# A change to a kernel

A Trainium2 kernel in raw Bass. Each change is traced through the code before it is run; then its result is given, and at the end why.

## The inputs

From the reference program:

~~~python
kernel_name = 'mk_seq_preln_d1_jaxref_r4_6a69b6'
~~~

The reference program's inputs, by name, type and shape:

~~~text
L0_attn_x: float32 [2, 1024, 512]
L0_attn_w_qkv: float32 [512, 1536]
L0_attn_w_out: float32 [512, 512]
L0_attn_decay_param: float32 [16]
L0_ffn_gate_w: float32 [512, 8]
L0_ffn_w_gate: float32 [8, 512, 352]
L0_ffn_w_up: float32 [8, 512, 352]
L0_ffn_w_down: float32 [8, 352, 512]
L0_ffn_sw_gate: float32 [512, 704]
L0_ffn_sw_up: float32 [512, 704]
L0_ffn_sw_down: float32 [704, 512]
~~~

## The kernel

This version passes the check below. Parts that the changes do not touch are left out, as marked.

~~~python
from contextlib import ExitStack
import concourse.bass as bass
from concourse import mybir
P = 128
F32 = mybir.dt.float32
F32R = mybir.dt.float32r
F16 = mybir.dt.float16
BF16 = mybir.dt.bfloat16
I32 = mybir.dt.int32
U32 = mybir.dt.uint32
ALU = mybir.AluOpType
ACT = mybir.ActivationFunctionType
# ... lines 13 to 19 stand in the diff
    B, S, D = x.shape
    T = B * S
    HEADS = decay.shape[0]
    DH = D // HEADS
    E, _, F = w_gate.shape
    KC = D // P
    NT = T // P
    BLK = 512
    TPB = BLK // P
    NB = T // BLK
    BPS = S // BLK
    HALVES = sw_gate.shape[1] // F
    assert HALVES == 2 and NT % 4 == 0 and D == BLK
    FC = (F + P - 1) // P
    FCOL = [P * c for c in range(FC - 1)] + [F - P]
    OVER = P * FC - F
    TOPK = 2
    JOBS = (TOPK * T - E) // P + E
    JOBS -= 1 if (TOPK * T + E * (P - 1)) // P < JOBS else 0
    JW = JOBS + JOBS % 2
# ... lines 40 to 42 left out
    with ExitStack() as ctx:
        def sb(name, shape, dt=F32, stack=ctx):
            return stack.enter_context(nc.sbuf_tensor(name, shape, dt))
        def psum(name, shape, dt=F32, stack=ctx):
            return stack.enter_context(nc.psum_tensor(name, shape, dt))
        def sem(name):
            return ctx.enter_context(nc.semaphore(name))
# ... lines 50 to 90 left out
        x2 = asb("x2", [P, 2, D])
        xn2 = asb("xn2", [P, 2, D])
# ... lines 93 to 95 left out
        msb = lambda name, shape, dt=F32: sb(name, shape, dt, moe)
        GU = KC * F
        DN = FC * D
        sg = msb("sg", [P, 2, GU])
# ... lines 100 to 110 stand in the diff
        hid_scale = msb("hid_scale", [P, SETS])
        y_scale = msb("y_scale", [P, SETS])
        wg = msb("wg", [P, E, GU])
        wu = msb("wu", [P, E, GU])
        wd = msb("wd", [P, E, DN])
        x_job = msb("x_job", [P, 2, D])
        xT = msb("xT", [P, 2, 2, KC, P], F16)
        silu = msb("silu", [P, F])
        hid = msb("hid", [P, F])
        hidT = msb("hidT", [P, 2, FC, P], F16)
        y_job = msb("y_job", [P, 2, D])
# ... lines 122 to 152 left out
        count = esb("count", [P, E, NT])
# ... lines 154 to 168 left out
        job_silu = msb("job_silu", [P, JW])
        job_hid = msb("job_hid", [P, JW])
        job_y = msb("job_y", [P, JW])
        idx_in = msb("idx_in", [P, 2], I32)
        idx_out = msb("idx_out", [P, 2], I32)
        moe.close()
        pa = ExitStack()
        turn = psum("turn", [P, KC, P], stack=pa)
        RING = 5
        ring = [psum(f"ring{i}", [P, BLK], stack=pa) for i in range(RING)]
        ps_den = psum("ps_den", [P, BLK], stack=pa)
        ps_gate = psum("ps_gate", [P, NT, 4 * E], stack=pa)
        pa.close()
# ... lines 182 to 197 stand in the diff
        blocks = range(NB)
        chunks = range(KC)
        ps_rank, ps_acc = ps_rt[:, 0:2 * P], ps_rt[:, 2 * P:2 * P + 2 * JW]
# ... lines 201 to 213 stand in the diff
        k_item = lambda n, c: items[(n, c, "k")]
        q_item = lambda n, c: items[(n, c, "q")]
        v_item = lambda n, c: items[(n, c, "v")]
        release = []
# ... lines 218 to 228 left out
        def _(pe):
            def split_product(ps, pairs):
# ... lines 231 to 233 left out
                for i, (a, b) in enumerate(steps):
                    ins = pe.matmul(ps, a, b, start=(i == 0), stop=(i == len(steps) - 1))
# ... lines 236 to 240 left out
            def turn_x1(t):
# ... lines 242 to 244 left out
                for k in chunks:
                    ins = pe.transpose(turn[:, k, :], xn[:, k * P:(k + 1) * P], ident[:, :])
                ins.then_inc(s["turned1"], 1)
# ... lines 248 to 257 left out
            def sum_heads(n, c):
                i = n * KC + c
                pe.wait_ge(s["qk_s"], i + 1)
                if n and c == 0:
                    pe.wait_ge(s["den_max"], n)
# ... lines 263 to 279 left out
            def turn_x2(t):
# ... lines 281 to 283 left out
                for k in chunks:
                    ins = pe.transpose(turn[:, k, :], xn2[:, t % 2, k * P:(k + 1) * P], ident[:, :])
                ins.then_inc(s["turned2"], 1)
            def gate(t):
# ... lines 288 to 290 left out
                for k in chunks:
                    ins = pe.matmul(ps_gate[:, t, 0:E], xn2T[:, k, :], gw[:, k, :], start=(k == 0),
                                    stop=(k == KC - 1))
                ins.then_inc(s["gate_mm"], 1)
# ... lines 295 to 300 left out
            for n in blocks:
# ... lines 302 to 313 left out
                pe.wait_ge(s["lo1"], (n + 1) * TPB)
# ... lines 315 to 344 left out
            sum_heads(NB - 1, KC - 1)
            for j in range(TPB):
                if j:
                    gate((NB - 2) * TPB + j - 1)
                turn_x2((NB - 2) * TPB + j)
            gate((NB - 1) * TPB - 1)
# ... lines 351 to 359 stand in the diff
                    pe.wait_ge(s["xT_s"], t)
                for k in chunks:
                    ins = pe.transpose(turn_x[:, k, :], x_job[:, b, k * P:(k + 1) * P], ident[:, :])
                ins.then_inc(s["turned_x"], 1)
            def turn_tile(t, b, first=False):
                turn_job(t, b, "xin", t, first)
            def turn_gathered(r, b):
                turn_job(NT + r, b, "gin", r)
            def product(ps, a, w, n, start, stop):
                steps = [(i, j, k) for k in range(n) for i, j in ((0, 0), (0, 1), (1, 0))]
                for q, (i, j, k) in enumerate(steps):
# ... lines 371 to 393 stand in the diff
                ins = product(ps_y[:, :], [hidT[:, h] for h in range(2)], w, FC, start, stop)
                if stop:
                    ins.then_inc(s["y_mm"], 1)
            halfword = lambda w, j, n, at, m: w.bitcast(F16)[:, j * n + at:j * n + at + m]
            def shared_gu(w, half):
                def chunk(j, k):
                    at = (k % 2) * HALVES * F + half * F
                    return halfword(w[:, k // 2, :], j, GU, at, F)
                return chunk
            def shared_unit(half):
                return shared_gu(sg, half), shared_gu(su, half)
            def shared_down(half):
                return lambda j, c: halfword(sd[:, half, :], j, DN, c * D, D)
            def routed_unit(r):
                e = pe.value_load(job_e[0:1, bass.ds(r, 1)], min_val=0, max_val=E - 1)
                return (lambda j, k: wg16[:, e, j * GU + k * F:j * GU + (k + 1) * F],
                        lambda j, k: wu16[:, e, j * GU + k * F:j * GU + (k + 1) * F])
            def rank_tokens():
                pe.wait_ge(s["picked_s"], 1)
                flat = picked[:, :, :].rearrange("p t e -> p (t e)")
                pe.matmul(ps_rank[:, 0:P], tri[:, :], flat, start=True, stop=True).then_inc(s["route_mm"], 1)
                pe.matmul(ps_rank[:, P:2 * P], ones[:, :], flat, start=True, stop=True).then_inc(s["route_mm"], 1)
            def table_product(m, b, start=False, stop=False):
# ... lines 417 to 492 stand in the diff
            job_step(JOBS - 3, 0)
            job_step(JOBS - 2, 1, ahead=1)
            job_step(JOBS - 1, 0, ahead=0)
        @block.sync
        def _(sp):
# ... lines 498 to 518 left out
            for c in chunks:
                if c == 0:
                    sp.wait_ge(s["w_lo"], KC)
                sp.dma_start(w_raw[:, 0:D], w_out[c * P:(c + 1) * P, :]).then_inc(s["w_out_in"], 16)
                sp.wait_ge(s["w_lo"], KC + c + 1)
            sp.dma_start(gw[:, :, :], gate_w.rearrange("(k p) e -> p k e", p=P)).then_inc(s["gw_in"], 16)
# ... lines 525 to 535 left out
            for n in range(NB + 1):
# ... lines 537 to 539 left out
                if n == NB:
                    sp.wait_ge(s["q_mm"], NB * KC)
                    for dst, src in shared:
                        sp.dma_start(dst, src).then_inc(s["shared_in"], 16)
# ... lines 544 to 555 left out
            for q in range(2):
                sp.wait_ge(s[f"yo{q}"], 16 * ((NT + JOBS - 1 - q) // 2 + 1))
        @block.gpsimd
        def _(pool):
            step = [0]
            def const(ins):
                step[0] += 1
                ins.then_inc(s["cst_a"], 1)
# ... lines 564 to 575 left out
            def rstd_of(mv, ve, rs, gate, value, got, done):
                pool.wait_ge(s[gate], value)
                pool.tensor_scalar(ve, mv, LN_EPS, None, ALU.add).then_inc(s[got], 1)
# ... lines 579 to 597 left out
            for n in range(NB + 2):
                for t in (2, 3):
                    if n >= 2:
                        rstd_2((n - 2) * TPB + t)
                if n + 1 < NB:
                    for t in range(TPB):
                        rstd_1((n + 1) * TPB + t)
                for t in (0, 1):
                    if 1 <= n <= NB:
# ... lines 607 to 621 stand in the diff
            const(pool.memset(zeros[:, :], 0.0))
            for ap in (out, xn2_d):
                for a in range(8):
                    pool.dma_start(ap[T:ROWS, a * (D // 8):(a + 1) * (D // 8)], zeros[:, :])\
# ... lines 626 to 631 left out
            for ap, pat, b0, mult in ((iota_e, [[1, E]], 0, 0), (iota_j, [[1, JW]], 0, 0),
                                      (iota_p, [[1, P]], 0, 0), (token_1, [[0, TOPK], [P, NT]], 1, 1),
# ... lines 634 to 643 left out
            def gather(r, b, first=False):
                if not first:
                    pool.wait_ge(s[f"gin{b}"], 8 * (r - b))
                pool.tensor_copy(idx_in[:, b:b + 1], job_tok[:, bass.ds(r, 1)]).then_inc(s["idxg_s"], 1)
# ... lines 648 to 651 left out
                pool.indirect_dma_start(x_job[:, b, :], None, xn2_d[:, :],
                                        bass.IndirectOffsetOnAxis(idx_in[:, b:b + 1], 0))\
                    .then_inc(s[f"gin{b}"], 16)
            def scatter(r, b):
                pool.wait_ge(s[f"yo{1 - b}"], 16 * (NT // 2) + 8 * (r + b))
                pool.tensor_copy(idx_out[:, b:b + 1], job_tok[:, bass.ds(r, 1)]).then_inc(s["idxs_s"], 1)
                seen, ready = pool.to_reg(r + 1), pool.to_reg(NT + r + 1)
                pool.wait_ge(s["x2_out0"], 8 * NT)
                pool.wait_ge(s["idxs_s"], seen)
                pool.wait_ge(s["y_s"], ready)
                pool.indirect_dma_start(out[:, :], bass.IndirectOffsetOnAxis(idx_out[:, b:b + 1], 0),
# ... lines 663 to 671 stand in the diff
            for r in range(AHEAD):
                gather(r, r % 2, first=r < 2)
                if r < AHEAD - 1:
                    add_shared(NT - AHEAD + 1 + r)
            with pool.Fori(0, (JOBS - AHEAD) // 2) as i:
# ... lines 677 to 679 left out
            gather(JOBS - 1, 0)
            for r in range(JOBS - AHEAD - 1, JOBS):
                scatter(r, r % 2)
        @block.scalar
        def _(act):
            act.wait_ge(s["dec_in"], 16 * (P // DH))
            act.activation(dec[:, :], dec[:, :], ACT.Exp, scale=-1.0).then_inc(s["dec_e"], 1)
            def hi_x(t):
                act.wait_ge(s["turned1"], t + 1)
                if t >= 2 * TPB:
                    act.wait_ge(s["q_mm"], KC * (t // TPB - 1))
                n, j = t // TPB, t % TPB
                act.copy(xnT_h[:, n % 2, :, j * P:(j + 1) * P], turn[:, :, :]).then_inc(s["hi1"], 1)
            def hi_w(k):
# ... lines 694 to 696 left out
                else:
                    act.wait_ge(s["w_out_in"], 16 * (k - KC + 1))
                    act.copy(wo_h[:, k - KC, :], w_raw[:, 0:D]).then_inc(s["w_hi"], 1)
            def phi_parts(n, c, which):
                i = n * KC + c
                item = k_item if which == 0 else q_item
                act.wait_ge(s["k_mm" if which == 0 else "q_mm"], i + 1)
# ... lines 704 to 709 left out
            def hi_a(n, c):
                i = n * KC + c
                act.wait_ge(s["a_s"], i + 1)
                if n:
                    act.wait_ge(s["out_mm"], n * TPB)
# ... lines 715 to 730 left out
            for n in blocks:
# ... lines 732 to 745 left out
                for j in range(TPB):
                    if n + 1 < NB:
                        hi_x((n + 1) * TPB + j)
# ... lines 749 to 752 left out
                phi_parts(n, 3, 0)
                phi_parts(n, 3, 1)
            for t in range((NB - 2) * TPB, (NB - 1) * TPB):
# ... lines 756 to 762 stand in the diff
                    act.wait_ge(s["over_0"], 1)
                elif x < E and kind == 0:
# ... lines 765 to 773 stand in the diff
                if m:
                    act.wait_ge(s["split_s"], m)
                n = w.shape[1]
                act.activation(planes_of(n)[:, 0, :], w, ACT.Copy, scale=scale[:, x, kind:kind + 1])\
                    .then_inc(s["upper_s"], 1)
# ... lines 779 to 789 stand in the diff
            def move_y(t, b, first=False):
                act.wait_ge(s["y_mm"], t + 1)
                if not first:
                    act.wait_ge(s[f"yo{b}"], 8 * (t - b))
                act.activation(y_job[:, b, :], ps_y[:, :], ACT.Copy, scale=y_scale[:, E:E + 1])\
                    .then_inc(s["y_s"], 1)
            def load_job_x(t, b, first=False):
# ... lines 797 to 825 stand in the diff
                    if t + 3 < NT:
                        load_job_x(t + 3, (t + 3) % 2)
                else:
                    if t == NT - 1:
                        upper_xT(NT + 1, 1)
# ... lines 831 to 842 stand in the diff
            with act.Fori(0, (JOBS - 3) // 2) as i:
                job_step(2 * i, 0)
                job_step(2 * i + 1, 1)
            job_step(JOBS - 3, 0)
            job_step(JOBS - 2, 1, ahead=1)
            job_step(JOBS - 1, 0, ahead=0)
        @block.vector
        def _(dve):
            loc = [0]
            def link(ins):
                loc[0] += 1
                ins.then_inc(s["d_route"], 1)
                dve.wait_ge(s["d_route"], loc[0])
            dve.wait_ge(s["dec_e"], 1)
            dve.tensor_scalar(dec[:, :], dec[:, :], 1.0, None, ALU.add).then_inc(s["dec_1"], 1)
# ... lines 858 to 867 left out
            def norm_x(t):
# ... lines 869 to 873 left out
                dve.tensor_scalar(xn[:, :], x_in[:, b, :], mean_var[:, b, 0:1], rstd[:, b:b + 1],
                                  ALU.subtract, ALU.mult).then_inc(s["xn1"], 1)
# ... lines 876 to 881 left out
            def lo_w(k):
# ... lines 883 to 886 left out
                else:
                    dve.tensor_tensor(wo_l[:, k - KC, :], w_raw[:, 0:D], wo_h[:, k - KC, :].bitcast(F32),
                                      ALU.subtract).then_inc(s["w_lo"], 1)
            def states(n, c):
# ... lines 891 to 897 left out
                dve.scalar_tensor_tensor(out=phi_k[:, :], in0=exp_z[:, 0, :], scalar=1.0, in1=relu_z[:, 0, :],
                                         op0=ALU.min, op1=ALU.add).then_inc(s["phik_s"], 1)
# ... lines 900 to 906 left out
                dve.tensor_tensor_scan(run_k[:, :], dcol, phi_k[:, :], 0.0 if start else carry[:, 0, c:c + 1],
                                       ALU.mult, ALU.add).then_inc(s["sk_s"], 1)
                dve.wait_ge(s["kv_s"], i + 1)
                dve.tensor_tensor_scan(run_kv[:, :], dcol, kv[:, :], 0.0 if start else carry[:, 1, c:c + 1],
                                       ALU.mult, ALU.add).then_inc(s["skv_s"], 1)
            def query(n, c):
                i = n * KC + c
                dve.wait_ge(s["q_act"], i + 1)
                dve.scalar_tensor_tensor(out=phi_q[:, :], in0=exp_z[:, 1, :], scalar=1.0, in1=relu_z[:, 1, :],
                                         op0=ALU.min, op1=ALU.add).then_inc(s["phiq_s"], 1)
# ... lines 917 to 921 left out
                dve.tensor_tensor(qk[:, c % 2, :], phi_q[:, :], run_k[:, :], ALU.mult).then_inc(s["qk_s"], 1)
# ... lines 923 to 927 left out
                dve.tensor_tensor(num[:, n % 2, c, :], phi_q[:, :], run_kv[:, :], ALU.mult).then_inc(s["num_s"], 1)
            def denominators(n):
# ... lines 930 to 932 left out
                dve.tensor_scalar(den[:, :], ps_den[0:HEADS, :], DEN_EPS, None, ALU.max).then_inc(s["den_max"], 1)
                dve.wait_ge(s["den_max"], n + 1)
# ... lines 935 to 937 left out
            def divide(n):
                for c in chunks:
# ... lines 940 to 943 left out
                    dve.tensor_tensor(a, a, ring[items[(n, c, "ex")] % RING][:, :], ALU.mult).then_inc(s["a_s"], 1)
            def lo_a(n):
                for c in chunks:
                    i = n * KC + c
                    dve.wait_ge(s["ah_s"], i + 1)
                    if n:
                        dve.wait_ge(s["out_mm"], n * TPB)
                    dve.tensor_tensor(at_l[:, c, :], num[:, n % 2, c, :], at_h[:, c, :].bitcast(F32), ALU.subtract)\
                        .then_inc(s["al_s"], 1)
            def residual(t):
# ... lines 954 to 959 left out
                n, j = t // TPB, t % TPB
                dve.tensor_tensor(x2[:, b, :], ring[items[(n, j, "out")] % RING][:, :], x_res[:, b, :], ALU.add)\
# ... lines 962 to 966 left out
            def norm_2(t):
                b = t % 2
                dve.wait_ge(s["var2"], t + 1)
                dve.wait_ge(s["rstd2_s"], t + 1)
                if t >= 2:
                    dve.wait_ge(s[f"xn2_out{b}"], 16 * (t // 2))
# ... lines 973 to 978 stand in the diff
            lo_w(0)
            lo_x(0)
            norm_x(1)
# ... lines 982 to 1034 left out
            t = (NB - 2) * TPB
# ... lines 1036 to 1038 left out
            denominators(NB - 1)
            divide(NB - 1)
            lo_a(NB - 1)
            t += TPB
            residual(t)
# ... lines 1044 to 1050 stand in the diff
            dve.wait_ge(s["logit_s"], 1)
            wide = lambda ap: ap.unsqueeze(2).broadcast_to([P, NT, E])
            def softmax_in():
                link(dve.tensor_reduce(row_a[:, :], logits[:, :, :], AX_X, ALU.max))
                dve.tensor_tensor(tab_a[:, :, :], logits[:, :, :], wide(row_a[:, :]), ALU.subtract)\
                    .then_inc(s["rt_exp_in"], 1)
            def softmax_out():
                dve.wait_ge(s["rt_exp"], 1)
                link(dve.tensor_reduce(row_a[:, :], tab_a[:, :, :], AX_X, ALU.add))
                link(dve.reciprocal(row_b[:, :], row_a[:, :]))
                link(dve.tensor_tensor(score[:, :, :], tab_a[:, :, :], wide(row_b[:, :]), ALU.mult))
            def best_two():
                for t in range(NT):
                    ins = dve.max(top[:, t, :], score[:, t, :])
                link(ins)
            def best_experts():
                for t in range(NT):
                    ins = dve.max_index(top_i[:, t, :], top[:, t, :], score[:, t, :])
                link(ins)
            def picks():
# ... lines 1071 to 1074 left out
                for k in range(TOPK):
                    ins = dve.tensor_tensor(pick[:, k], wide(top_f[:, k, :]), over_t, ALU.is_equal)
                link(ins)
                dve.tensor_tensor(picked[:, :, :], pick[:, 0], pick[:, 1], ALU.add).then_inc(s["picked_s"], 1)
            def first_slots():
                dve.wait_ge(s["route_mm"], 2)
# ... lines 1081 to 1113 left out
            def one_hots(m, b):
                at = bass.ds(m, 1)
                dve.wait_ge(s["route_mm"], m + 1)
                dve.tensor_scalar(hot_p[:, b, :], iota_p[:, :], slot_p[:, at], None, ALU.is_equal)
                dve.tensor_scalar(hot_j[:, b, 0, :], iota_j[:, :], slot_j[:, at], token_m[:, at],
                                  ALU.is_equal, ALU.mult)
                dve.tensor_scalar(hot_j[:, b, 1, :], iota_j[:, :], slot_j[:, at], weight_m[:, at],
                                  ALU.is_equal, ALU.mult).then_inc(s["hot_s"], 1)
            def tables():
                dve.wait_ge(s["route_mm"], 2 + TOPK * NT)
                link(dve.tensor_copy(job_tok1[:, :], ps_acc[:, 0:JW]))
                link(dve.tensor_copy(job_w[:, :], ps_acc[:, JW:2 * JW]))
                link(dve.tensor_scalar(job_pad[:, :], job_tok1[:, :], 0.0, spare[:, 0:1], ALU.is_equal, ALU.mult))
# ... lines 1127 to 1162 stand in the diff
                                       job_ec[:, :].unsqueeze(2).broadcast_to([P, JW, E]), ALU.is_equal))
                for out_ap, values in ((job_silu, silu_scale), (job_hid, hid_scale), (job_y, y_scale)):
                    link(dve.tensor_tensor(past[:, :, :], job_is[:, :, :],
                                           values[:, 0:E].unsqueeze(1).broadcast_to([P, JW, E]), ALU.mult))
                    link(dve.tensor_reduce(out_ap[:, :], past[:, :, :], AX_X, ALU.add))
                dve.tensor_tensor(job_y[:, :], job_y[:, :], job_w[:, :], ALU.mult).then_inc(s["tables_s"], 1)
                dve.wait_ge(s["tables_s"], 2)
            def rest_xT(t, b):
# ... lines 1171 to 1182 stand in the diff
                dve.tensor_tensor(hidT[:, 1], turn_h[:, 0:FC, :], hidT[:, 0], ALU.subtract).then_inc(s["hidT_s"], 1)
            def weigh_y(r, b):
                t = NT + r
                dve.wait_ge(s["y_mm"], t + 1)
# ... lines 1187 to 1215 stand in the diff
                if SPLIT_UNIT <= u < SPLIT_UNIT + 3 * E:
                    split(SHARED_PIECES + u - SPLIT_UNIT)
                if u in routing:
                    routing[u]()
                if FIRST_TABLE <= t <= LAST_TABLE:
                    for j in range(2):
                        one_hots(4 * (t - FIRST_TABLE) + 2 * half + j, j)
# ... lines 1223 to 1229 stand in the diff
            with dve.Fori(0, (JOBS - 3) // 2) as i:
                job_step(2 * i, 0)
                job_step(2 * i + 1, 1)
            job_step(JOBS - 3, 0)
            job_step(JOBS - 2, 1, ahead=1)
            job_step(JOBS - 1, 0, ahead=0)
_INS = ['L0_attn_x', 'L0_attn_w_qkv', 'L0_attn_w_out', 'L0_attn_decay_param', 'L0_ffn_gate_w', 'L0_ffn_w_gate',
        'L0_ffn_w_up', 'L0_ffn_w_down', 'L0_ffn_sw_gate', 'L0_ffn_sw_up', 'L0_ffn_sw_down']
def kernel(**inputs):
# ... lines 1239 to 1248 left out
    B, S, D = inputs['L0_attn_x'].shape
# ... lines 1250 to 1253 left out
~~~

## The check

Each version is built for the chip and then run in the instruction-level simulator with its race detector on. The run must end, and the outputs must be finite and agree with the reference within bounds. A version can fail by a data race, a semaphore race, a deadlock, NaN or inf, wrong values, a read of memory that it has not written, or a refusal by the build. The simulator fills memory that was never written with NaN and refuses most reads of bytes that still belong to an earlier tile. The race detector takes semaphore waits and drains, with what follows from them, as order. Queue order serves between TensorE's matmuls and transposes, except in the row-tile case below; on another engine it does not order a compute instruction's write after an earlier compute instruction's read, whatever the distance. It also counts as data races, when nothing orders them, two engines on one PSUM bank and 32-partition quadrant, reads included; two matmuls from different row tiles of one tiling mode into one bank and quadrant; and two Pool instructions in which different Q7 cores both read or both write the same 16 partitions, the cores being counted from each operand's start partition. A wait on an engine's compute instruction covers its earlier compute instructions. Most reads of SBUF or PSUM bytes last written under another tensor's name are refused, padding included.

## Change 1, to the kernel above

~~~diff
--- before.py
+++ after.py
@@ -13,7 +13,7 @@
 AX_X = mybir.AxisListType.X
 LN_EPS = 1e-5
 DEN_EPS = 1e-6
-HID_SCALE = 2.0 ** -33
+HID_SCALE = 2.0 ** -23
 LN_SCALE = 2.0 ** 11
 def preln_decay_attention_moe(nc, x, w_qkv, w_out, decay, gate_w, w_gate, w_up, w_down,
                               sw_gate, sw_up, sw_down, out):
@@ -100,11 +100,11 @@
         su = msb("su", [P, 2, GU])
         sd = msb("sd", [P, HALVES, DN])
         planes = msb("planes", [P, 2, DN], F16)
-        junk = msb("junk", [P, DN], BF16)
         SETS = E + 1
-        mag = msb("mag", [P, SETS, 3, 2])
-        mag_all = msb("mag_all", [P, SETS, 3, 2])
-        mag_max = msb("mag_max", [P, SETS, 3])
+        squares = msb("squares", [P, DN], BF16)
+        ones_h = msb("ones_h", [P, P], BF16)
+        col_max = msb("col_max", [P, SETS, 3])
+        half_exp = msb("half_exp", [P, SETS, 3], I32)
         scale = msb("scale", [P, SETS, 3])
         unscale = msb("unscale", [P, SETS, 3])
         silu_scale = msb("silu_scale", [P, SETS])
@@ -182,16 +182,17 @@
         pm = ExitStack()
         turn_x = psum("turn_x", [P, KC, P], stack=pm)
         turn_h = psum("turn_h", [P, 4, P], stack=pm)
-        ps_g = [psum(f"ps_g{i}", [P, 512], stack=pm) for i in range(2)]
-        ps_u = [psum(f"ps_u{i}", [P, 512], stack=pm) for i in range(2)]
+        ps_g = psum("ps_g", [P, 512], stack=pm)
+        ps_u = psum("ps_u", [P, 512], stack=pm)
         ps_y = psum("ps_y", [P, D], stack=pm)
         ps_rt = psum("ps_rt", [P, 512], stack=pm)
+        ps_norm = psum("ps_norm", [P, 512], stack=pm)
         pm.close()
         names = """w_in w_out_in w_hi w_lo consts dec_in dec_e dec_1 dec_ok gw_in xl0 xl1 stat1 var1 veps1 rstd1
             xn1 turned1 hi1 lo1 k_mm v_mm q_mm k_act q_act phik_s kv_s sk_s skv_s carry_s phiq_s qk_s num_s
             den_mm den_max rden_s ex_mm a_s ah_s al_s out_mm xr0 xr1 x2_s stat2 var2 veps2 rstd2_s xn2_s
             turned2 xn2T_s gate_mm logit_s x2_out0 x2_out1 xn2_out0 xn2_out1 pad_out cst_a cst_b
-            shared_in over_0 w0 w1 w2 w3 w4 w5 w6 w7 mag_s mag_all_s set_s upper_s split_s abs_s d_set d_route rt_exp rt_exp_in picked_s hot_s route_mm tables_s
+            shared_in over_0 w0 w1 w2 w3 w4 w5 w6 w7 square_s norm_mm max_s set_s upper_s split_s abs_s d_set d_route rt_exp rt_exp_in picked_s hot_s route_mm tables_s
             xin0 xin1 gin0 gin1 turned_x xTh_s xT_s g_mm u_mm silu_s hid_s turned_h hidTh_s hidT_s y_mm y_s idxg_s idxs_s yo0 yo1""".split()
         s = {n: sem(n) for n in names}
         block = ctx.enter_context(nc.Block())
@@ -201,13 +202,14 @@
         SHARED_DMAS = 2 + 2 * HALVES
         FIRST_TABLE = 4
         LAST_TABLE = FIRST_TABLE + TOPK * NT // 4 - 1
-        assert JOBS % 2 == 1 and FIRST_TABLE % 2 == 0 and LAST_TABLE % 2 == 1 and LAST_TABLE < NT - 3
+        assert JOBS % 2 == 1 and LAST_TABLE < NT - 2
         pieces = [(E, kind, h, w[:, h]) for kind, w in enumerate((sg, su, sd)) for h in range(2)]
         SHARED_PIECES = len(pieces)
         pieces += [(e, kind, 0, w[:, e]) for e in range(E) for kind, w in enumerate((wg, wu, wd))]
         SPLIT_UNIT = 6
-        MAG_UNIT = 1
-        assert SPLIT_UNIT + 3 * E <= HALVES * NT - 1
+        NORM_UNIT = 1
+        assert SPLIT_UNIT >= NORM_UNIT + 5 and SPLIT_UNIT + 3 * E <= HALVES * NT - 1
+        norm_unit = lambda u: SHARED_PIECES + u - NORM_UNIT if NORM_UNIT <= u < NORM_UNIT + 3 * E else None
         def planes_of(n):
             return planes[:, :, :].rearrange("p a n -> p (a n)")[:, 0:2 * n].rearrange("p (a n) -> p a n", a=2)
         items = {}
@@ -351,9 +353,26 @@
             expand(NB - 1)
             for j in range(TPB):
                 output(NB - 1, j)
+            def column_norms(m):
+                x, kind, h, w = pieces[m]
+                pe.wait_ge(s["square_s"], m + 1)
+                if m == 0:
+                    pe.wait_ge(s["den_max"], NB)
+                elif x < E or (kind and h == 0):
+                    pe.wait_ge(s["max_s"], kind if x == E else 3 + 3 * x + kind)
+                first, last = x < E or h == 0, x < E or h == 1
+                n = F if kind < 2 else D
+                count = w.shape[1] // n
+                for k in range(count):
+                    ins = pe.matmul(ps_norm[:, 0:n], ones_h[:, :], squares[:, k * n:(k + 1) * n],
+                                    start=(first and k == 0), stop=(last and k == count - 1))
+                ins.then_inc(s["norm_mm"], 1)
             for t in range((NB - 1) * TPB, NT):
                 turn_x2(t)
                 gate(t)
+                if t < NT - 1:
+                    for m in range(2):
+                        column_norms(2 * (t - (NB - 1) * TPB) + m)
             def turn_job(t, b, sem_in, n_in, first=False):
                 pe.wait_ge(s[f"{sem_in}{b}"], 8 * (n_in - b) + 16)
                 if not first:
@@ -371,23 +390,23 @@
                     ins = pe.matmul(ps, a[i][:, k, :], w(j, k), start=(start and q == 0),
                                     stop=(stop and q == len(steps) - 1))
                 return ins
-            def gate_product(u, b, t, tb, w, first=False):
+            def gate_product(u, t, tb, w, first=False):
                 pe.wait_ge(s["xT_s"], t + 1)
                 if not first:
-                    pe.wait_ge(s["silu_s"], u - 1)
-                product(ps_g[b][:, 0:F], [xT[:, tb, h] for h in range(2)], w, KC, True, True).then_inc(s["g_mm"], 1)
-            def up_product(u, b, tb, w, first=False):
+                    pe.wait_ge(s["silu_s"], u)
+                product(ps_g[:, 0:F], [xT[:, tb, h] for h in range(2)], w, KC, True, True).then_inc(s["g_mm"], 1)
+            def up_product(u, tb, w, first=False):
                 if not first:
-                    pe.wait_ge(s["hid_s"], u - 1)
-                product(ps_u[b][:, 0:F], [xT[:, tb, h] for h in range(2)], w, KC, True, True).then_inc(s["u_mm"], 1)
-            def turn_hidden(u, b, first=False):
+                    pe.wait_ge(s["hid_s"], u)
+                product(ps_u[:, 0:F], [xT[:, tb, h] for h in range(2)], w, KC, True, True).then_inc(s["u_mm"], 1)
+            def turn_hidden(u, first=False):
                 pe.wait_ge(s["hid_s"], u + 1)
                 if not first:
                     pe.wait_ge(s["hidT_s"], u)
                 for c, col in enumerate(FCOL):
                     ins = pe.transpose(turn_h[:, c, :], hid[:, col:col + P], ident[:, :])
                 ins.then_inc(s["turned_h"], 1)
-            def down_product(u, b, t, w, start, stop, first=False):
+            def down_product(u, t, w, start, stop, first=False):
                 pe.wait_ge(s["hidT_s"], u + 1)
                 if start and not first:
                     pe.wait_ge(s["y_s"], t)
@@ -417,76 +436,54 @@
                 pe.wait_ge(s["hot_s"], m + 1)
                 pe.matmul(ps_acc[:, :], hot_p[:, b, :], hot_j[:, b].rearrange("p a j -> p (a j)"),
                           start=start, stop=stop).then_inc(s["route_mm"], 1)
-            def tile_steps(t, b, routing, first=False, last=False):
-                u = 2 * t
-                gate_w, up_w = shared_unit(1)
-                gate_product(u + 1, 1, t, b, gate_w, first)
-                turn_hidden(u, 0, first)
-                up_product(u + 1, 1, b, up_w, first)
-                if last:
-                    turn_gathered(0, 1 - b)
+            wg16, wu16, wd16 = (w[:, :, :].bitcast(F16) for w in (wg, wu, wd))
+            pe.wait_ge(s["split_s"], 2)
+            turn_tile(0, 0, True)
+            gate_w, up_w = shared_unit(0)
+            gate_product(0, 0, 0, gate_w, True)
+            pe.wait_ge(s["split_s"], 4)
+            up_product(0, 0, up_w, True)
+            for u in range(HALVES * NT):
+                t, half = u // 2, u % 2
+                t_next = (u + 1) // 2
+                if u + 1 < HALVES * NT:
+                    gate_w, up_w = shared_unit(1 - half)
                 else:
-                    turn_tile(t + 1, 1 - b)
-                down_product(u, 0, t, shared_down(0), True, False, first)
-                routing(0)
-                if last:
+                    pe.wait_ge(s["split_s"], len(pieces))
+                    pe.wait_ge(s["tables_s"], 1)
                     gate_w, up_w = routed_unit(0)
-                else:
-                    gate_w, up_w = shared_unit(0)
-                gate_product(u + 2, 0, t + 1, 1 - b, gate_w)
-                turn_hidden(u + 1, 1)
-                up_product(u + 2, 0, 1 - b, up_w)
-                if last:
-                    turn_gathered(1, b)
-                down_product(u + 1, 1, t, shared_down(1), False, True)
-                routing(1)
-            wg16, wu16, wd16 = (w[:, :, :].bitcast(F16) for w in (wg, wu, wd))
-            no_routing = lambda half: None
-            turn_tile(0, 0, True)
-            pe.wait_ge(s["split_s"], SHARED_PIECES)
-            gate_w, up_w = shared_unit(0)
-            gate_product(0, 0, 0, 0, gate_w, True)
-            up_product(0, 0, 0, up_w, True)
-            tile_steps(0, 0, no_routing, first=True)
-            tile_steps(1, 1, lambda half: rank_tokens() if half == 0 else None)
-            tile_steps(2, 0, no_routing)
-            tile_steps(3, 1, no_routing)
-            def open_tables(half):
-                for j in range(2):
-                    table_product(2 * half + j, j, start=(half == 0 and j == 0))
-            def close_tables(half):
-                for j in range(2):
-                    m = TOPK * NT - 4 + 2 * half + j
-                    table_product(m, j, stop=(half == 1 and j == 1))
-            tile_steps(FIRST_TABLE, 0, open_tables)
-            tile_steps(FIRST_TABLE + 1, 1, lambda half: [table_product(4 + 2 * half + j, j) for j in range(2)])
-            with pe.Fori(FIRST_TABLE // 2 + 1, LAST_TABLE // 2) as i:
-                for b in range(2):
-                    t = 2 * i + b
-                    tile_steps(t, b, lambda half: [table_product(4 * (t - FIRST_TABLE) + 2 * half + j, j)
-                                                   for j in range(2)])
-            tile_steps(LAST_TABLE - 1, 0, lambda half: [table_product(TOPK * NT - 8 + 2 * half + j, j)
-                                                        for j in range(2)])
-            tile_steps(LAST_TABLE, 1, close_tables)
-            with pe.Fori((LAST_TABLE + 1) // 2, NT // 2 - 1) as i:
-                for b in range(2):
-                    tile_steps(2 * i + b, b, no_routing)
-            tile_steps(NT - 2, 0, no_routing)
-            pe.wait_ge(s["split_s"], len(pieces))
-            pe.wait_ge(s["tables_s"], 1)
-            tile_steps(NT - 1, 1, no_routing, last=True)
+                gate_product(u + 1, t_next, t_next % 2, gate_w)
+                turn_hidden(u, u == 0)
+                up_product(u + 1, t_next % 2, up_w)
+                if half == 0 and t < NT - 1:
+                    turn_tile(t + 1, (t + 1) % 2)
+                elif half == 0:
+                    turn_gathered(0, 0)
+                elif t == NT - 1:
+                    turn_gathered(1, 1)
+                if u == 0:
+                    pe.wait_ge(s["split_s"], SHARED_PIECES)
+                down_product(u, t, shared_down(half), half == 0, half == 1, t == 0)
+                if u == 2:
+                    rank_tokens()
+                if FIRST_TABLE <= t <= LAST_TABLE:
+                    for j in range(2):
+                        m = 4 * (t - FIRST_TABLE) + 2 * half + j
+                        table_product(m, j, start=m == 0, stop=m == TOPK * NT - 1)
+                if norm_unit(u) is not None:
+                    column_norms(norm_unit(u))
             def job_step(r, b, ahead=2):
                 u = HALVES * NT + r
                 if ahead >= 1:
                     gate_w, up_w = routed_unit(r + 1)
-                    gate_product(u + 1, 1 - b, NT + r + 1, 1 - b, gate_w)
-                turn_hidden(u, b)
+                    gate_product(u + 1, NT + r + 1, 1 - b, gate_w)
+                turn_hidden(u)
                 if ahead >= 1:
-                    up_product(u + 1, 1 - b, 1 - b, up_w)
+                    up_product(u + 1, 1 - b, up_w)
                 if ahead >= 2:
                     turn_gathered(r + 2, b)
                 e = pe.value_load(job_e[0:1, bass.ds(r, 1)], min_val=0, max_val=E - 1)
-                down_product(u, b, NT + r, lambda j, c: wd16[:, e, j * DN + c * D:j * DN + (c + 1) * D], True, True)
+                down_product(u, NT + r, lambda j, c: wd16[:, e, j * DN + c * D:j * DN + (c + 1) * D], True, True)
             with pe.Fori(0, (JOBS - 3) // 2) as i:
                 job_step(2 * i, 0)
                 job_step(2 * i + 1, 1)
@@ -607,15 +604,8 @@
                         rstd_2((n - 1) * TPB + t)
             pool.wait_ge(s["q_mm"], NB * KC)
             for h in range(HALVES):
-                ins = pool.memset(sd[0:OVER, h, (FC - 1) * D:DN], 0.0)
-            ins = pool.memset(mag[:, :, :, :], 0.0)
-            ins.then_inc(s["over_0"], 1)
-            def total(x, n):
-                pool.wait_ge(s["mag_s"], n)
-                pool.partition_all_reduce(mag_all[:, x].rearrange("p k h -> p (k h)"),
-                                          mag[:, x].rearrange("p k h -> p (k h)"), P, bass.bass_isa.ReduceOp.max)\
-                    .then_inc(s["mag_all_s"], 1)
-            total(E, SHARED_PIECES)
+                pool.memset(sd[0:OVER, h, (FC - 1) * D:DN], 0.0)
+            pool.memset(ones_h[:, :], 1.0).then_inc(s["over_0"], 1)
             pool.wait_ge(s["gate_mm"], NT)
             stores_done(pool)
             pool.memset(wd[0:OVER, :, (FC - 1) * D:DN], 0.0).then_inc(s["over_0"], 1)
@@ -663,9 +653,6 @@
                                         y_job[:, b, :], None, compute_op=ALU.add).then_inc(s[f"yo{b}"], 16)
             AHEAD = 4
             for t in range(NT - AHEAD + 1):
-                for e in range(E):
-                    if (MAG_UNIT + 3 * e + 2) // 2 == t:
-                        total(e, SHARED_PIECES + 3 * e + 3)
                 add_shared(t)
             pool.wait_ge(s["tables_s"], 1)
             pool.wait_ge(s["pad_out"], 16 * 16)
@@ -756,7 +743,7 @@
                 move_xn2T(t)
             for c in chunks:
                 hi_a(NB - 1, c)
-            def magnitudes(m):
+            def square(m):
                 x, kind, h, w = pieces[m]
                 if m == 0:
                     act.wait_ge(s["shared_in"], 16 * SHARED_DMAS)
@@ -765,9 +752,8 @@
                     act.wait_ge(s[f"w{x}"], 16 * 4)
                     act.wait_ge(s["over_0"], 2)
                 if m:
-                    act.wait_ge(s["mag_s"], m)
-                n = w.shape[1]
-                act.activation(junk[:, 0:n], w, ACT.Abs, accum_out=mag[:, x, kind, h:h + 1]).then_inc(s["mag_s"], 1)
+                    act.wait_ge(s["norm_mm"], m)
+                act.activation(squares[:, 0:w.shape[1]], w, ACT.Square).then_inc(s["square_s"], 1)
             def upper(m):
                 x, kind, h, w = pieces[m]
                 act.wait_ge(s["set_s"], 1 if x == E else x + 2)
@@ -779,11 +765,11 @@
             def upper_xT(t, b):
                 act.wait_ge(s["turned_x"], t + 1)
                 act.activation(xT[:, b, 0], turn_x[:, :, :], ACT.Copy, scale=LN_SCALE).then_inc(s["xTh_s"], 1)
-            def gate_silu(u, b, by, first=False):
+            def gate_silu(u, by, first=False):
                 act.wait_ge(s["g_mm"], u + 1)
                 if not first:
                     act.wait_ge(s["hid_s"], u)
-                act.activation(silu[:, :], ps_g[b][:, 0:F], ACT.Silu, scale=by).then_inc(s["silu_s"], 1)
+                act.activation(silu[:, :], ps_g[:, 0:F], ACT.Silu, scale=by).then_inc(s["silu_s"], 1)
             def upper_hidT(u, first=False):
                 act.wait_ge(s["turned_h"], u + 1)
                 act.copy(hidT[:, 0], turn_h[:, 0:FC, :]).then_inc(s["hidTh_s"], 1)
@@ -797,29 +783,33 @@
                 if not first:
                     act.wait_ge(s["turned_x"], t - 1)
                 act.dma_start(x_job[:, b, :], xn2_d[bass.ds(t * P, P), :]).then_inc(s[f"xin{b}"], 16)
-            for m in range(SHARED_PIECES):
-                magnitudes(m)
+            square(0)
             for t in range((NB - 1) * TPB, NT):
                 move_xn2T(t)
+                for m in (1, 2):
+                    if 2 * (t - (NB - 1) * TPB) + m < SHARED_PIECES:
+                        square(2 * (t - (NB - 1) * TPB) + m)
+            upper(0)
             act.wait_ge(s["gate_mm"], NT)
             stores_done(act)
             load_job_x(0, 0, True)
             load_job_x(1, 1, True)
-            for m in range(SHARED_PIECES):
-                upper(m)
+            upper(1)
             act.wait_ge(s["rt_exp_in"], 1)
             act.activation(tab_a[:, :, :], tab_a[:, :, :], ACT.Exp).then_inc(s["rt_exp"], 1)
             upper_xT(0, 0)
             load_job_x(2, 0)
+            for m in range(2, SHARED_PIECES):
+                upper(m)
             shared_by = silu_scale[:, E:E + 1]
-            gate_silu(0, 0, shared_by, True)
+            gate_silu(0, shared_by, True)
             for u in range(HALVES * NT):
                 t, half = u // 2, u % 2
                 if u + 1 < HALVES * NT:
-                    gate_silu(u + 1, 1 - half, shared_by)
+                    gate_silu(u + 1, shared_by)
                 else:
                     act.wait_ge(s["tables_s"], 2)
-                    gate_silu(u + 1, 0, job_silu[:, 0:1])
+                    gate_silu(u + 1, job_silu[:, 0:1])
                 upper_hidT(u)
                 if half == 0:
                     upper_xT(t + 1, (t + 1) % 2)
@@ -831,12 +821,12 @@
                     move_y(t, t % 2, first=t < 2)
                 if SPLIT_UNIT <= u < SPLIT_UNIT + 3 * E:
                     upper(SHARED_PIECES + u - SPLIT_UNIT)
-                if MAG_UNIT <= u < MAG_UNIT + 3 * E:
-                    magnitudes(SHARED_PIECES + u - MAG_UNIT)
+                if norm_unit(u) is not None:
+                    square(norm_unit(u))
             def job_step(r, b, ahead=2):
                 u = HALVES * NT + r
                 if ahead >= 1:
-                    gate_silu(u + 1, 1 - b, job_silu[:, bass.ds(r + 1, 1)])
+                    gate_silu(u + 1, job_silu[:, bass.ds(r + 1, 1)])
                 upper_hidT(u)
                 if ahead >= 2:
                     upper_xT(NT + r + 2, b)
@@ -973,6 +963,40 @@
                     dve.wait_ge(s["turned2"], t - 1)
                 dve.tensor_scalar(xn2[:, b, :], x2[:, b, :], mean_var2[:, b, 0:1], rstd2[:, b:b + 1],
                                   ALU.subtract, ALU.mult).then_inc(s["xn2_s"], 1)
+            setn = [0]
+            def set_link(ins):
+                setn[0] += 1
+                ins.then_inc(s["d_set"], 1)
+                dve.wait_ge(s["d_set"], setn[0])
+            def column_max(x, kind):
+                n = F if kind < 2 else D
+                dve.wait_ge(s["norm_mm"], 2 * (kind + 1) if x == E else SHARED_PIECES + 3 * x + kind + 1)
+                dve.tensor_reduce(col_max[:, x, kind:kind + 1], ps_norm[:, 0:n], AX_X, ALU.max).then_inc(s["max_s"], 1)
+            def set_scales(x, n):
+                dve.wait_ge(s["max_s"], 3 * n)
+                big, he, sc, un = col_max[:, x, :], half_exp[:, x, :], scale[:, x, :], unscale[:, x, :]
+                bits = lambda ap: ap.bitcast(I32)
+                set_link(dve.tensor_scalar(big, big, 2.0 ** -120, None, ALU.max))
+                set_link(dve.tensor_scalar(he, bits(big), 24, None, ALU.arith_shift_right))
+                set_link(dve.tensor_scalar(bits(un), he, 50, None, ALU.add))
+                set_link(dve.tensor_scalar(bits(un), bits(un), 1 << 23, None, ALU.mult))
+                set_link(dve.tensor_scalar(bits(sc), bits(un), -1, (127 + 127) << 23, ALU.mult, ALU.add))
+                dve.tensor_scalar(silu_scale[:, x:x + 1], un[:, 0:1], 1.0 / LN_SCALE, None, ALU.mult)
+                dve.tensor_scalar(hid_scale[:, x:x + 1], sc[:, 0:1], HID_SCALE / LN_SCALE, None, ALU.mult)
+                set_link(dve.tensor_scalar(y_scale[:, x:x + 1], un[:, 0:1], un[:, 1:2], 1.0 / HID_SCALE,
+                                           ALU.mult, ALU.mult))
+                dve.tensor_tensor(y_scale[:, x:x + 1], y_scale[:, x:x + 1], un[:, 2:3], ALU.mult)\
+                    .then_inc(s["set_s"], 1)
+                dve.wait_ge(s["set_s"], n)
+            def split(m):
+                x, kind, h, w = pieces[m]
+                n = w.shape[1]
+                both = planes_of(n)
+                dve.wait_ge(s["upper_s"], m + 1)
+                dve.scalar_tensor_tensor(out=both[:, 1, :], in0=w, scalar=scale[:, x, kind:kind + 1],
+                                         in1=both[:, 0, :], op0=ALU.mult, op1=ALU.subtract).then_inc(s["abs_s"], 1)
+                dve.wait_ge(s["abs_s"], m + 1)
+                dve.tensor_copy(w.bitcast(F16), both.rearrange("p a n -> p (a n)")).then_inc(s["split_s"], 1)
             stats_x(0)
             stats_x(1)
             norm_x(0)
@@ -1044,7 +1068,12 @@
             for j in range(1, TPB):
                 residual(t + j)
                 norm_2(t + j - 1)
+                if j >= 2:
+                    column_max(E, j - 2)
             norm_2(NT - 1)
+            column_max(E, 2)
+            set_scales(E, 1)
+            split(0)
             dve.wait_ge(s["gate_mm"], NT)
             dve.tensor_copy(logits[:, :, :], ps_gate[:, :, 0:E]).then_inc(s["logit_s"], 1)
             stores_done(dve)
@@ -1127,36 +1156,6 @@
                 dve.scalar_tensor_tensor(out=job_tok[:, :], in0=job_tok1[:, :], scalar=-1.0, in1=job_pad[:, :],
                                          op0=ALU.add, op1=ALU.add).then_inc(s["tables_s"], 1)
                 dve.wait_ge(s["tables_s"], 1)
-            setn = [0]
-            def set_link(ins):
-                setn[0] += 1
-                ins.then_inc(s["d_set"], 1)
-                dve.wait_ge(s["d_set"], setn[0])
-            def set_scales(x, n):
-                dve.wait_ge(s["mag_all_s"], n)
-                bits = lambda ap: ap.bitcast(I32)
-                big, sc, un = mag_max[:, x, :], scale[:, x, :], unscale[:, x, :]
-                set_link(dve.tensor_tensor(big, mag_all[:, x, :, 0], mag_all[:, x, :, 1], ALU.max))
-                set_link(dve.tensor_scalar(big, big, 2.0 ** -100, None, ALU.max))
-                set_link(dve.tensor_scalar(bits(big), bits(big), 0x7f800000, None, ALU.bitwise_and))
-                set_link(dve.tensor_scalar(bits(sc), bits(big), -1, (127 + 127 + 14) << 23, ALU.mult, ALU.add))
-                set_link(dve.tensor_scalar(bits(un), bits(sc), -1, (127 + 127) << 23, ALU.mult, ALU.add))
-                dve.tensor_scalar(silu_scale[:, x:x + 1], un[:, 0:1], 1.0 / LN_SCALE, None, ALU.mult)
-                dve.tensor_scalar(hid_scale[:, x:x + 1], sc[:, 0:1], HID_SCALE / LN_SCALE, None, ALU.mult)
-                set_link(dve.tensor_scalar(y_scale[:, x:x + 1], un[:, 0:1], un[:, 1:2], 1.0 / HID_SCALE,
-                                           ALU.mult, ALU.mult))
-                dve.tensor_tensor(y_scale[:, x:x + 1], y_scale[:, x:x + 1], un[:, 2:3], ALU.mult)\
-                    .then_inc(s["set_s"], 1)
-                dve.wait_ge(s["set_s"], n)
-            def split(m):
-                x, kind, h, w = pieces[m]
-                n = w.shape[1]
-                both = planes_of(n)
-                dve.wait_ge(s["upper_s"], m + 1)
-                dve.scalar_tensor_tensor(out=both[:, 1, :], in0=w, scalar=scale[:, x, kind:kind + 1],
-                                         in1=both[:, 0, :], op0=ALU.mult, op1=ALU.subtract).then_inc(s["abs_s"], 1)
-                dve.wait_ge(s["abs_s"], m + 1)
-                dve.tensor_copy(w.bitcast(F16), both.rearrange("p a n -> p (a n)")).then_inc(s["split_s"], 1)
             def job_scales():
                 dve.wait_ge(s["set_s"], E + 1)
                 link(dve.tensor_tensor(job_is[:, :, :], iota_e[:, :].unsqueeze(1).broadcast_to([P, JW, E]),
@@ -1171,12 +1170,12 @@
                 dve.wait_ge(s["xTh_s"], t + 1)
                 dve.scalar_tensor_tensor(out=xT[:, b, 1], in0=turn_x[:, :, :], scalar=LN_SCALE, in1=xT[:, b, 0],
                                          op0=ALU.mult, op1=ALU.subtract).then_inc(s["xT_s"], 1)
-            def hidden(u, b, by, first=False):
+            def hidden(u, by, first=False):
                 dve.wait_ge(s["silu_s"], u + 1)
                 dve.wait_ge(s["u_mm"], u + 1)
                 if not first:
                     dve.wait_ge(s["turned_h"], u)
-                dve.scalar_tensor_tensor(out=hid[:, :], in0=ps_u[b][:, 0:F], scalar=by, in1=silu[:, :],
+                dve.scalar_tensor_tensor(out=hid[:, :], in0=ps_u[:, 0:F], scalar=by, in1=silu[:, :],
                                          op0=ALU.mult, op1=ALU.mult).then_inc(s["hid_s"], 1)
             def rest_hidT(u):
                 dve.wait_ge(s["hidTh_s"], u + 1)
@@ -1187,29 +1186,30 @@
                 dve.wait_ge(s[f"yo{b}"], 8 * (t - b))
                 dve.tensor_scalar(y_job[:, b, :], ps_y[:, :], job_y[:, bass.ds(r, 1)], None, ALU.mult)\
                     .then_inc(s["y_s"], 1)
-            set_scales(E, 1)
-            for m in range(SHARED_PIECES):
+            softmax_in()
+            split(1)
+            rest_xT(0, 0)
+            for m in range(2, SHARED_PIECES):
                 split(m)
-                if m == 0:
-                    softmax_in()
             softmax_out()
             best_two()
-            rest_xT(0, 0)
             shared_by = hid_scale[:, E:E + 1]
-            hidden(0, 0, shared_by, True)
+            hidden(0, shared_by, True)
             routing = {0: best_experts, 1: picks, 3: first_slots, 4: slots, 5: job_experts,
                        2 * LAST_TABLE + 2: tables, HALVES * NT - 2: job_scales}
             for u in range(HALVES * NT):
                 t, half = u // 2, u % 2
                 rest_hidT(u)
                 if u + 1 < HALVES * NT:
-                    hidden(u + 1, 1 - half, shared_by)
+                    hidden(u + 1, shared_by)
                 else:
-                    hidden(u + 1, 0, job_hid[:, 0:1])
+                    hidden(u + 1, job_hid[:, 0:1])
                 if half == 0:
                     rest_xT(t + 1, (t + 1) % 2)
                 elif t == NT - 1:
                     rest_xT(NT + 1, 1)
+                if norm_unit(u - 1) is not None:
+                    column_max((u - 1 - NORM_UNIT) // 3, (u - 1 - NORM_UNIT) % 3)
                 for e in range(E):
                     if u == SPLIT_UNIT + 3 * e - 1:
                         set_scales(e, e + 2)
@@ -1223,7 +1223,7 @@
             def job_step(r, b, ahead=2):
                 rest_hidT(HALVES * NT + r)
                 if ahead >= 1:
-                    hidden(HALVES * NT + r + 1, 1 - b, job_hid[:, bass.ds(r + 1, 1)])
+                    hidden(HALVES * NT + r + 1, job_hid[:, bass.ds(r + 1, 1)])
                 if ahead >= 2:
                     rest_xT(NT + r + 2, b)
                 weigh_y(r, b)
~~~

### Trace

1. The diff, in order.
- `HID_SCALE` goes from 2^-33 to 2^-23.
- SBUF: `junk`, `mag`, `mag_all`, `mag_max` go; `squares`, `ones_h`, `col_max`, `half_exp` come.
- PSUM: `ps_g` and `ps_u` become single; `ps_norm` is added. Semaphores `square_s`, `norm_mm`, `max_s` replace the mag ones.
- Constants: looser assert, `NORM_UNIT`, `norm_unit`.
- PE: `column_norms`, six calls in the attention tail, products without a buffer index, the tile loop unrolled by unit.
- Pool: memset of `ones_h`; the partition reductions go.
- ACT: `square` replaces `magnitudes`; `upper(0)` and `upper(1)` move earlier.
- DVE: `column_max`, new `set_scales`, earlier `split(0)`, reordered prologue.

2. PSUM space. Phase pa holds `turn`, five rings, `ps_den`, `ps_gate`: 8 banks. Phase pm holds `turn_x`, `turn_h`, `ps_g`, `ps_u`, `ps_y`, `ps_rt`, `ps_norm`: 7. In allocation order `ps_norm` falls on the bank of `ps_den`. Its first write is guarded by `pe.wait_ge(s["den_max"], NB)`, the last reader of `ps_den`. `ps_g`, `ps_u`, `ps_y`, `ps_rt` fall on rings 1 to 4. Their first writer waits `xT_s` >= 1, which DVE raises after its last `residual`. The banks are free.

3. Is `ones_h` written before PE reads it? Pool increments `over_0` on that memset. ACT's `square(0)` waits `over_0` >= 1, and PE waits `square_s` >= 1. The chain covers it, and covers the earlier `sd` memsets too.

4. Tail, deadlock test. PE at index 0: turn, gate, norms 0 and 1. ACT: `square(0)`, `move_xn2T`, then squares 1 and 2, waiting `norm_mm` >= 1 and 2. PE norms 0 needs `square_s` 1, norms 1 needs 2.
Index 1: norms 2 needs `max_s` >= 1. DVE at j=2 runs `norm_2` for index 1, then `column_max(E, 0)`, which needs `norm_mm` 2, already given at index 0.
Index 2: norms 4 needs `max_s` >= 2. DVE at j=3 gives it from `norm_mm` 4. PE's turn at index 3 needs `norm_2(NT - 1)`, which follows without a new norm. `column_max(E, 2)` needs 6, given at index 2. ACT's `square(5)` waits 5. No cycle.

5. Prologue. ACT: `upper(0)` (set_s 1), `gate_mm`, loads, `upper(1)` (split_s 1), Exp, `upper_xT(0, 0)`, uppers 2 to 5. DVE: `split(0)`, logits, `softmax_in`, `split(1)`, `rest_xT(0, 0)`, splits 2 to 5, `softmax_out`. PE waits `split_s` 2 before the first turn. DVE reaches 2 before it waits for `xTh_s`. Gate uses both `sg` pieces (2), up both `su` pieces (4), down waits for 6. All match the piece order.

6. Single `ps_g` and `ps_u`. `gate_product(u+1)` waits `silu_s` >= u+1, so ACT has read unit u. `up_product(u+1)` waits `hid_s` >= u+1, so DVE has read it. Old indices u-1 allowed two buffers; u is right for one. `silu` is protected by `hid_s`, `hid` by `turned_h`. `hidT` is rewritten after `turned_h` >= u+2, and PE issues that turn after `down_product(u)`; the Trainium skill states that matmuls complete in program order.

7. Does the unit loop cycle? At u PE issues gate(u+1), turn_hidden(u), up(u+1), turn_tile, down(u), table, norm. ACT: silu(u+1), hidT(u), xT(t+1). DVE: rest_hidT(u), hidden(u+1), rest_xT(t+1). At odd u gate needs `xT_s` t+2, given by DVE at u-1. `upper_xT(t+1)` overwrites the buffer of tile t-1, whose last product precedes the turn. At u=2NT-2 PE turns gather 0 and at u=2NT-1 gather 1, in the buffers the old schedule used. The `first` flags and shortened argument lists match all calls, job steps included.

8. Routed norms. At u, k=u-1 and m=6+k. PE waits `square_s` >= m+1 and `max_s` >= 3+k. DVE at u runs `column_max` for k-1, needing `norm_mm` = 6+k, given at PE's u-1. DVE's preceding waits are all met before PE's norm at u. ACT's `square(m)` waits `norm_mm` >= m, also from u-1. `squares` is thus free.
`set_scales(e)` at u=5+3e wants `max_s` >= 3e+6; by then DVE has issued 3e+7 while routed columns remain. For the last e=E-1 all 3+3E are issued or due earlier, and the want is 3E+3. Closed.

9. Tables. m=4(t-4)+2·half+j; buffer j alternates with m. One-hot m waits `route_mm` >= m+1, meaning two rank products and m-1 table products, so product m-2 has finished. Start at m=0, stop at the last. Rank columns share the bank, but they are read by DVE before the first one-hot.

10. Removed work. Pool's `total` waits only ordered the mags. Does `split` overwrite weights still being squared? `split(m)` waits `upper_s` m+1, and ACT's square of that piece came earlier in its queue, so the wait covers it.

11. Numbers. `ones_h` times squares gives a full column sum of squares on every partition (for the shared gate and up weights, that of two columns together). With biased exponent X, he=floor(X/2) and un=2^(he-77). Then norm/un lies from about 2^13.5 to 2^14.5, so scaled weights stay below fp16's 65504. Bits of sc are 254·2^23 minus un's bits; both are multiples of 2^23, exact in the fp32 ALU. The clamp 2^-120 gives he=3, still a normal exponent.
The normalized row norm is at most sqrt(512)=22.6. Scaled u and g are below 2^19 each, so hid is below 2^38·2^-23=2^15, in range. Typical hid is near 2^5, fine for a high and low fp16 pair. `y_scale` is un0·un1·un2/HID_SCALE and cancels the sc0·HID_SCALE that hid_scale brings in, the up weights' scale and sd's scale.

12. Legality. bf16 operands into fp32 PSUM; F <= 512 and D = 512 columns fit one bank. Each DVE instruction has at most one PSUM input. The 24-bit shift acts on raw int32 bits. Same-engine dependences in `set_scales` go through `set_link`, `max_s` or `set_s`.

13. SBUF aliasing. `squares` keeps the size and place of `junk`. If E is 8, mags took 216+216+108=540 bytes; `ones_h`, `col_max`, `half_exp` take 256+108+108=472. `scale` and its followers are now written before `stores_done(dve)`, and `planes` before `stores_done(act)`. `planes` lies between `sd` and the old `junk`, both already written early. What attention tensor lies under `scale` is in left-out lines, so this stays open, without evidence of a fault.

14. Weighing. No printed line yields a race, a cycle or a range error. The riskiest new access is the first PE write to `ps_norm` over `ps_den`, closed by `pe.wait_ge(s["den_max"], NB)`. The remaining doubt is the earlier writes to `planes` and `scale`. The forecast is a pass.

Verdict before the run: it passes the check (chance of passing: 80 in 100).

### Result

The version deadlocked.

~~~text
DeadlockException: Deadlock detected!
simulate(): machine quiescent with 28 timeline(s) still parked — deadlock:
  core 0 I-1209: parked on SemWait { wait: SyncWait { sync_type: semaphore, id: 150, ant_name: Some("xn2T_s"), wait_mode: sem_ge_imm, wait_value: Some(13), wait_reg: None }, receive_overhead_ns: 29 }
  core 0 I-3959: parked on SemWait { wait: SyncWait { sync_type: semaphore, id: 148, ant_name: Some("xn2_s"), wait_mode: sem_ge_imm, wait_value: Some(15), wait_reg: None }, receive_overhead_ns: 0 }
  core 0 I-4156: parked on SemWait { wait: SyncWait { sync_type: semaphore, id: 145, ant_name: Some("var2"), wait_mode: sem_ge_imm, wait_value: Some(16), wait_reg: None }, receive_overhead_ns: 35 }
[cut]
~~~

## Trying a fix

The shown timelines wait for `xn2T_s` 13, `xn2_s` 15 and `var2` 16; the rest is cut. With NT = 16, these likely are PE's `gate(12)`, a user of xn2 tile 14, and Pool's `rstd_2(15)`. After `norm_2(13)`, DVE enters the new `column_max(E, 0)`, which waits for `norm_mm` 2. That needs `square(0)`, so `over_0` 1. Pool raises it only after its loop, whose last step `rstd_2(15)` needs `var2` 16, hence `residual(15)`, which stands behind that `column_max` in DVE's queue. ACT, stopped in `square(0)`, never reaches `move_xn2T(12)`. The call under `if j >= 2:` sets the cycle off. With Pool's memsets at their place, no shared column maximum may precede `residual(15)`. Moving it on DVE leaves the Pool memsets at their place; hoisting them could meet attention tensors still in use.

~~~diff
--- before.py
+++ after.py
@@ -1069,8 +1069,7 @@
                 residual(t + j)
                 norm_2(t + j - 1)
-                if j >= 2:
-                    column_max(E, j - 2)
             norm_2(NT - 1)
-            column_max(E, 2)
+            for kind in range(3):
+                column_max(E, kind)
             set_scales(E, 1)
             split(0)
~~~

DVE now finishes every residual and norm before it waits for `norm_mm`. `norm_2(15)` needs `turned2` 14, and PE's turn of tile 13 precedes norm 2, the first that needs `max_s`. The three maxima then wait for `norm_mm` 2, 4 and 6, each freeing the next pair, so no cycle remains there. Counts and memory are unchanged. What may still surface is a hidden fault: early writes to `scale` or `planes` over attention bytes, or the numbers. Chance of passing: 80 in 100.

The patched version passed the check.

The run confirms that, with the three maxima after `norm_2(NT - 1)`, the simulator finds no deadlock and the values agree; the patched version was not run on a chip. The patch cures the fault and gives up the interleaving of `column_max` with the last residuals. Raising `over_0` earlier on Pool might break the cycle too. That hoisting "could meet attention tensors", who waits for `xn2T_s` and `xn2_s`, and that `var2` 16 needs `residual(15)` rest on left-out lines.

## Why change 1 failed

The deciding rule is that each queue stops at an unmet wait, so an increment that stands behind that wait cannot come. Before the change DVE had no wait on the weight statistics among its residuals, so Pool could finish its loop although ACT already stood at `over_0`. A chip would hang too (not run), since the hang guide in the Trainium skill lists unsatisfiable semaphore waits as a cause.

The trace in hindsight. Step 4 went wrong. It said `column_max(E, 0)` "needs `norm_mm` 2, already given at index 0" and closed with "No cycle", without asking when `square(0)` could start. Step 3 had quoted the dependence of `square(0)` on `over_0`, but used it only to show that `ones_h` and the `sd` padding are written first. It never placed Pool's memset in Pool's own order.

The printed code shows the loop's `rstd_2((n - 2) * TPB + t)` for t in (2, 3) at n = NB + 1, and the `over_0` memset after the loop. Step 4 also let index 0's gate go ahead freely, although `move_xn2T(12)` stands behind `square(0)` on ACT.

Step 14's statement that no printed line yields a cycle is false for the same reason, and its forecast rested on step 4. Step 1 is wrong in a detail on which nothing turns: `upper(1)` does not move earlier, since it still follows `load_job_x(1, 1, True)`. The doubt that step 14 kept, the earlier writes to `planes` and `scale`, brought no fault in the check of the patched version.

To carry over. When a change puts a new wait between steps that another engine's loop depends on, trace the awaited increment back through every engine to its first producer, and check that this producer does not stand behind that loop in its own queue.
